# A change to a kernel

A Trainium2 kernel in raw Bass. Each change is traced through the code before it is run; then its result is given, and at the end why.

## The inputs

From the reference program:

~~~python
kernel_name = 'mk_prb_d1_jaxref_r4_4ffff2'
~~~

The reference program's inputs, by name, type and shape:

~~~text
L0_attn_x: float32 [16, 512, 256]
L0_attn_log_lambda: float32 [64]
L0_attn_B_w: float32 [64, 256]
L0_attn_C_w: float32 [256, 64]
L0_attn_D_skip: float32 [256]
L0_attn_ssm_norm_w: float32 [256]
L0_attn_ffn_norm_w: float32 [256]
L0_attn_w1: float32 [688, 256]
L0_attn_w2: float32 [256, 688]
L0_attn_w3: float32 [688, 256]
L0_ffn_gate_w: float32 [32, 256]
L0_ffn_gate_bias: float32 [32]
L0_ffn_w_gate: float32 [32, 128, 256]
L0_ffn_w_up: float32 [32, 128, 256]
L0_ffn_w_down: float32 [32, 256, 128]
L0_ffn_sh_gate: float32 [256, 256]
L0_ffn_sh_up: float32 [256, 256]
L0_ffn_sh_down: float32 [256, 256]
~~~

## The kernel

This version passes the check below. Parts that the changes do not touch are left out, as marked.

~~~python
from contextlib import ExitStack
import concourse.bass as bass
from concourse import mybir
P = 128
F32 = mybir.dt.float32
BF16 = mybir.dt.bfloat16
U32 = mybir.dt.uint32
ALU = mybir.AluOpType
ACT = mybir.ActivationFunctionType
AX_X = mybir.AxisListType.X
ds = bass.ds
D = 256
DC = D // P
N_STATE = 64
D_FF = 688
FT = -(-D_FF // P)
E = 32
NG = 8
# ... lines 19 to 22 left out
SHARED = 256
# ... lines 24 to 26 left out
ACCS = 4
ROW = D + 2
WEXP = 3 * D
GT = 4
G = GT * P
def is_(i, n):
    return isinstance(i, int) and i == n
class Steps:
    def __init__(self, eng, sem):
        self.eng, self.sem, self.base, self.n = eng, sem, 0, 0
    def done(self, ins):
        ins.then_inc(self.sem, 1)
        self.n += 1
    def wait(self):
        self.eng.wait_ge(self.sem, self.base + self.n)
    def enter(self, i, per):
        self.start = (self.base, self.n, per)
        self.base, self.n = self.base + self.n + i * per, 0
    def leave(self, count):
        base, n, per = self.start
        assert self.n == per, (self.n, per)
        self.base, self.n = base + n + count * per, 0
def build(nc, x, log_lambda, BT, CT, D_skip, ssm_w, ssm_w_col, ffn_w_col, w13T, w2T, gateT, gate_bias, wexp,
          shguT, shdT, out):
    T = x.shape[0]
    NT = T // P
    GROUPS = T // G
    NTILE = T * K // P + E
    NSLOT = NTILE * P
    PAIRS = NTILE // 2
    RING = 8
    CH = FT + SHARED // P
# ... lines 59 to 66 left out
    sorted_rows = nc.dram_tensor("sorted_rows", [NSLOT + P, ROW], F32).ap()
    accs = [nc.dram_tensor(f"acc{a}", [T + P, D], F32).ap() for a in range(ACCS)]
    tile_expert_dram = nc.dram_tensor("tile_expert_dram", [P * TE_C], U32).ap()
    with ExitStack() as ctx:
        def sb(name, shape, dt=F32):
            return ctx.enter_context(nc.sbuf_tensor(name, shape, dt))
        def sem(name):
            return ctx.enter_context(nc.semaphore(name))
        big = sb("big", [P, E * WEXP])
        xs = big[:, 0:NT * D].rearrange("p (t d) -> p t d", d=D)
# ... lines 77 to 80 left out
        w13 = sb("w13", [P, 2, DC, D_FF])
        w2 = sb("w2", [P, FT, D])
        shgu = sb("shgu", [P, 2, DC, SHARED])
        shd = sb("shd", [P, SHARED // P, D])
        bT = sb("bT", [P, DC, N_STATE])
        cT = sb("cT", [N_STATE, D])
        gT = sb("gT", [P, DC, E])
        skip_w = sb("skip_w", [P, D])
        ssmw_row = sb("ssmw_row", [P, D])
        ssmw_col = sb("ssmw_col", [P, DC])
        ffnw_col = sb("ffnw_col", [P, DC])
        bias_row = sb("bias_row", [P, E])
        loglam = sb("loglam", [N_STATE, 1])
        lam = sb("lam", [N_STATE, 1])
        ident = sb("ident", [P, P])
        before = sb("before", [P, P], BF16)
# ... lines 97 to 100 left out
        rms_eps = sb("rms_eps", [P, 1])
        stage = sb("stage", [P, K, ROW])
        stage_idx = sb("stage_idx", [P, K], U32)
        meta = sb("meta", [P, 3, K // 2, E])
        eq, eq_w, eq_s = (meta[:, j, :, :] for j in range(3))
        pad_row = sb("pad_row", [P, ROW])
        pad_starts = sb("pad_starts", [P, E], U32)
        bn6 = sb("bn6", [P, 2, GT, 6])
        mv4 = sb("mv4", [P, 2, GT, 2])
        mv = sb("mv", [P, NT, 2])
        rstd = sb("rstd", [P, NT])
        nmr = sb("nmr", [P, NT])
        rinv = sb("rinv", [P, NT])
# ... lines 114 to 117 left out
        arena = sb("arena", [P, 13824])
        at = [0]
        def take(n):
# ... lines 121 to 129 stand in the diff
        restart_et = sb("restart_et", [P, 512], BF16)
        work = stage[:, :, :].rearrange("p k w -> p (k w)")[:, 0:W]
        sel = sb("sel", [P, W])[:, :]
        logits, masked = tables[:, 0, :], tables[:, 0, :]
        scores = tables[:, 1, :]
# ... lines 135 to 141 left out
        gs_tg, rank_tg, beats_tg = (a.rearrange("p (t g) -> p t g", g=NG) for a in (gs, rank, beats))
        flat_meta = meta[:, :, :, :].rearrange("p a k e -> p (a k e)")
        ne, ntf, endt, base, nt_f, ones_e, full_f = (flat_meta[:, j * E:(j + 1) * E] for j in range(7))
        nt_u, full_u = nt_f.bitcast(U32), full_f.bitcast(U32)
        full = flat_meta[:, 7 * E:8 * E]
        den = flat_meta[:, 8 * E:8 * E + NT]
        te_cmp = sel[:, 0:TE_C * E].rearrange("p (c e) -> p c e", e=E)
        te_f = sel[:, TE_C * E:TE_C * E + TE_C]
        tile_i = sb("tile_i", [P, TE_C], U32)
# ... lines 151 to 179 stand in the diff
        dve_step = sem("dve_step")
# ... lines 181 to 198 stand in the diff
        routing_done = sem("routing_done")
        te_ready = sem("te_ready")
        te_stored = sem("te_stored")
        te_loaded = sem("te_loaded")
        lam_ready = sem("lam_ready")
        xn_ready = sem("xn_ready")
# ... lines 205 to 218 left out
        h_made = sem("h_made")
        down_ready = sem("down_ready")
        part_ready = sem("part_ready")
        part_stored = [sem(f"part_stored{j}") for j in range(2)]
# ... lines 223 to 237 left out
        ey_stored = [sem(f"ey_stored{j}") for j in range(RING)]
        f_loaded = [sem(f"f_loaded{j}") for j in range(4)]
# ... lines 240 to 246 stand in the diff
        LATE_HALVES = [7, 8, 9]
        def staged(g, halves):
            if isinstance(g, int) and not FIRST <= g <= LAST:
# ... lines 250 to 252 left out
        def apart(eng, *waits):
            values = [v if isinstance(v, int) else eng.to_reg(v) for _, v in waits]
            eng.wait_ge(consts_made, 1)
            for (s, _), v in zip(waits, values):
                eng.wait_ge(s, v)
        def groups(eng, body, step=None, per=0):
            for g in range(3):
                body(g, g % 2)
            with eng.Fori(0, (GROUPS - 6) // 2) as it:
                if step:
                    step.enter(it, per)
                for j in range(2):
                    body(2 * it + 3 + j, 1 - j)
                if step:
# ... lines 267 to 275 stand in the diff
                for j in range(4):
                    body(4 * it + j, j)
                if step:
                    step.leave(GROUPS // 4 - 2)
            for g in range(GROUPS - 4, GROUPS):
                body(g, g % 4)
        def first_apart(eng, count, body):
            body(0)
            with eng.Fori(1, count) as i:
                body(i)
        def pairs(eng, body):
            for n in range(1, RING):
                body(n, n)
            with eng.Fori(0, PAIRS // RING - 2) as it:
                for q in range(RING):
# ... lines 291 to 296 stand in the diff
                for j in range(4):
                    if not is_(it, 0):
                        sp.wait_ge(x_loaded[j], 16 * it)
# ... lines 300 to 320 stand in the diff
                sp.dma_start(tile_expert_dram.rearrange("(p c) -> p c", c=TE_C), te_u[:, :]).then_inc(te_stored, 16)
# ... lines 322 to 333 stand in the diff
                    lo = (LAST - FIRST) * BATCH * D
                    sp.dma_start(big[:, lo:], wexp[:, lo:]).then_inc(wexp_loaded, 16)
                elif not isinstance(g, int) or FIRST <= g < LAST:
                    sp.wait_ge(stage_x[1], BATCH * (g + (1 - FIRST)))
                    sp.dma_start(big[:, ds((g - FIRST) * BATCH * D, BATCH * D)],
                                 wexp[:, ds((g - FIRST) * BATCH * D, BATCH * D)]).then_inc(wexp_loaded, 16)
# ... lines 340 to 347 stand in the diff
                        sp.wait_ge(ey_stored[q], 32 * it)
                    sp.dma_start(rows[q], sorted_rows[ds((RING * it + q) * 2 * P, 2 * P), :]
                                 .rearrange("(s p) w -> p s w", p=P)).then_inc(rows_loaded[q], 16)
            first_apart(sp, PAIRS // RING, load_rows)
            for q in range(RING):
                sp.wait_ge(ey_stored[q], 32 * (PAIRS // RING))
            def load_sums(it):
                for q in range(4):
                    if not is_(it, 0):
                        sp.wait_ge(f_summed[q], it)
# ... lines 358 to 362 left out
        def _(pool):
            step = Steps(pool, pool_step)
# ... lines 365 to 376 left out
            step.wait()
            nc.gpsimd.affine_select(out=ident[:, :], in_=ident[:, :], compare_op=ALU.not_equal, fill=1.0, base=0,
                                    pattern=[[-1, P]], channel_multiplier=1)
            nc.gpsimd.affine_select(out=before[:, :], in_=before[:, :], compare_op=ALU.is_gt, fill=0.0, base=0,
                                    pattern=[[1, P]], channel_multiplier=-1)
            nc.gpsimd.memset(restart_te.rearrange("p (t e) -> p t e", e=E)[:, :, 0:1], 0.0)
# ... lines 383 to 389 stand in the diff
                    for k in range(K // 2 * half, K // 2 * (half + 1)):
                        pool.indirect_dma_start(
                            out=sorted_rows, out_offset=bass.IndirectOffsetOnAxis(ap=stage_idx[:, k:k + 1], axis=0),
                            in_=stage[:, k, :], in_offset=None).then_inc(scattered[half], 16)
            first_apart(pool, NT, scatter_tile)
            pool.wait_ge(accs_zeroed, 16 * (ACCS + (ACCS - 1) * GROUPS))
            pool.wait_ge(part_stored[0], 16 * GROUPS // 2)
            pool.wait_ge(part_stored[1], 16 * GROUPS // 2)
            def add_results(it):
                for q in range(RING):
                    waits = [(ey_act, RING * it + (q + 1)), (ey_dve, RING * it + (q + 1))]
                    if q >= 2:
                        waits.append((ey_stored[q - 2], 32 * it + 32))
                    elif not is_(it, 0):
                        waits.append((ey_stored[q + RING - 2], 32 * it))
                    apart(pool, *waits)
                    for s in range(2):
                        pool.indirect_dma_start(
                            out=accs[(2 * q + s) % ACCS],
                            out_offset=bass.IndirectOffsetOnAxis(ap=rows[q].bitcast(U32)[:, s, D:D + 1], axis=0),
                            in_=ey[q][:, s, :], in_offset=None, compute_op=ALU.add).then_inc(ey_stored[q], 16)
            first_apart(pool, PAIRS // RING, add_results)
# ... lines 412 to 460 stand in the diff
                    last = nc.scalar.activation(xT[:, c, :], ps[:, c, :], ACT.Copy)
                last.then_inc(xT_ready, 1)
            def rms_z(n):
# ... lines 464 to 467 left out
                step.wait()
# ... lines 469 to 475 left out
            def gate_tile(g, s):
                act.wait_ge(gu_ready, CH * g + s + 1)
                if not is_(g, 0) or s >= 2:
                    act.wait_ge(h_made, CH * g + s - 1)
                m = f_rows(s)
                nc.scalar.activation(gate[s % 2][0:m, :], ps[0:m, 2 + 2 * (s % 2), :], ACT.Silu
                                     ).then_inc(gate_ready, 1)
            def stage_half(i, half):
                if is_(i, 0):
                    act.wait_ge(routing_done, 1)
                else:
                    apart(act, (scattered[half], 16 * (K // 2) * i))
                nc.scalar.activation(stage[:, K // 2 * half:K // 2 * (half + 1), 0:D],
                                     xs[:, ds(i, 1), :].to_broadcast([P, K // 2, D]), ACT.Identity,
                                     bias=nmr[:, ds(i, 1)], scale=rstd[:, ds(i, 1)]).then_inc(stage_x[half], 1)
# ... lines 491 to 504 stand in the diff
                for i, half in staged(g, LATE_HALVES):
                    stage_half(i, half)
# ... lines 507 to 512 stand in the diff
            def rT_copy(n, par):
                act.wait_ge(rposed, n + 1)
                nc.scalar.activation(rT[par], ps[:, par, :], ACT.Copy).then_inc(rT_ready, 1)
            def e_gate(n, par):
# ... lines 517 to 534 left out
            with act.Fori(0, FN // 4) as it:
                for q in range(4):
                    act.wait_ge(f_summed[q], it + 1)
# ... lines 538 to 542 left out
        def _(dve):
            step = Steps(dve, dve_step)
            tt, tsc = nc.vector.tensor_tensor, nc.vector.tensor_scalar
            def do(ins):
                step.done(ins)
                step.wait()
            def a0_stats(g, j):
                dve.wait_ge(x_loaded[j], 16 * (g // 4 + 1) if isinstance(g, int) else 4 * (g - j) + 16)
                for t in range(GT):
                    last = nc.vector.bn_stats(bn6[:, j % 2, t, :], xs[:, ds(g * GT + t, 1), :]
                                              .rearrange("p t d -> p (t d)"))
                step.done(last)
                apart(dve, (dve_step, step.base + step.n))
                for t in range(GT):
# ... lines 557 to 588 stand in the diff
                v = [sc.rearrange("p (n j) -> p n j", j=EG)[:, :, j] for j in range(EG)]
                tt(hi01, v[0], v[1], ALU.max)
# ... lines 591 to 609 stand in the diff
                      beats.unsqueeze(2).to_broadcast([P, NT * NG, EG]), ALU.mult))
            def r_top8(s):
                for j in range(2 * GT):
                    last = nc.vector.max(max8[:, s % 2, j, :], masked_te[:, 2 * GT * s + j, :])
                do(last)
                for j in range(2 * GT):
                    t = 2 * GT * s + j
                    last = nc.vector.match_replace(repl_te[:, t, :], max8[:, s % 2, j, :], masked_te[:, t, :], -1e30)
                step.done(last)
            def r_select():
                step.wait()
                tt(sel, repl, masked, ALU.not_equal).then_inc(sel_ready, 1)
            def r_order():
                dve.wait_ge(sel_ready, 1)
                do(nc.vector.tensor_tensor_scan(work, restart_te, sel, 0.0, ALU.mult, ALU.add))
                do(nc.vector.scalar_tensor_tensor(order_te, sel_te, -101.0, work_te, ALU.mult, ALU.add))
            def r_slots(b):
                r = slice(512 * b, 512 * (b + 1))
                dve.wait_ge(ranks_ready, b + 1)
                do(nc.vector.tensor_tensor_scan(work[:, r], restart_et[:, :], ps[:, 6, :], 0.0, ALU.mult, ALU.add))
                do(nc.vector.tensor_copy(ne[:, b * 512 // NT:(b + 1) * 512 // NT],
                                         work[:, r].rearrange("p (e t) -> p e t", t=NT)[:, :, NT - 1]))
                do(tt(work[:, r], work[:, r], ps[:, 6, :], ALU.subtract))
                tt(work[:, r], work[:, r], ps[:, 7, :], ALU.add).then_inc(ranks_used, 1)
            def r_bases():
# ... lines 635 to 638 left out
                do(tsc(full_u, full_u, P.bit_length() - 1, None, ALU.logical_shift_right))
                nc.vector.memset(ones_e, 1.0)
                nc.vector.tensor_copy(full, full_u)
                do(nc.vector.tensor_copy(ntf, nt_u))
# ... lines 643 to 649 stand in the diff
                      base.unsqueeze(2).to_broadcast([P, E, NT]), ALU.add))
            def r_weights():
                do(tt(weight_te, scores_te, sel_te, ALU.mult))
            def r_weight_sums():
                do(nc.vector.tensor_reduce(den, weight_te, AX_X, ALU.add))
                do(tsc(den, den, 1e-20, None, ALU.add))
                do(nc.vector.reciprocal(den, den))
                do(tsc(den, den, ROUTE_SCALE, None, ALU.mult))
            def r_weight_table():
                do(tt(weight_te, weight_te, den.unsqueeze(2).to_broadcast([P, NT, E]), ALU.mult))
            def r_tile_experts():
# ... lines 661 to 663 left out
                do(nc.vector.tensor_reduce(te_f, te_cmp, AX_X, ALU.add))
                do(tsc(te_f, te_f, float(E - 1), float(WEXP), ALU.min, ALU.mult))
                do(nc.vector.tensor_copy(te_u[:, :], te_f))
                dve.sem_inc(te_ready, 1)
# ... lines 668 to 699 stand in the diff
                   rinv[:, ds(n * GT, GT)].unsqueeze(2).to_broadcast([P, GT, N_STATE]), ALU.mult
                   ).then_inc(bu_scaled, 1)
# ... lines 702 to 705 left out
            def make_x1(n, par):
# ... lines 707 to 717 left out
                dve.wait_ge(part_stored[par], 8 * (n - par))
# ... lines 719 to 725 left out
            def h_tile(g, s):
                m = f_rows(s)
                dve.wait_ge(gate_ready, CH * g + s + 1)
                tt(h[0:m, s, :], gate[s % 2][0:m, :], ps[0:m, 3 + 2 * (s % 2), :], ALU.mult).then_inc(h_made, 1)
            def stage_meta_half(i, half):
# ... lines 731 to 734 left out
                else:
                    dve.wait_ge(scattered[half], 16 * (K // 2) * i)
# ... lines 737 to 742 left out
                with nc.allow_low_precision(reason="one term of each sum isn't zero, an integer below 2**24"):
                    nc.vector.tensor_reduce(stage_idx[:, ks], eq_s, AX_X, ALU.add
                                            ).then_inc(stage_meta[half], 1)
            def finish_part(g, par):
                dve.wait_ge(down_ready, g + 1)
                for b in range(2):
                    last = tt(part[par][:, 2 * b:2 * b + 2, :], part[par][:, 2 * b:2 * b + 2, :],
                              ps[:, 6 + b, :].rearrange("p (t d) -> p t d", d=D), ALU.add)
                last.then_inc(part_ready, 1)
            def dve_group(g, par):
                more = not is_(g, GROUPS - 1)
# ... lines 754 to 760 stand in the diff
                    if more and s == 2:
                        bu_scale(g + 1)
                    if more and s == 3:
                        scan(g + 1)
                    if more and s == 4:
                        make_x1(g + 1, 1 - par)
                if more:
                    make_z(g + 1)
                route_late(g)
# ... lines 770 to 783 stand in the diff
                dve.wait_ge(eg_ready, n + 1)
                tt(eh[par], eg[par], ps[:, 2 + par, :].rearrange("p (s u i) -> p s u i", s=2, u=2)[:, :, 1, :],
                   ALU.mult).then_inc(eh_ready, 1)
# ... lines 787 to 790 left out
            def ehT_copy(n, par):
                dve.wait_ge(ehposed, n + 1)
                nc.vector.tensor_copy(ehT[par], ps[:, 4 + par, 0:2 * P]).then_inc(ehT_ready, 1)
# ... lines 794 to 801 left out
            def sum_accs(it):
                for q in range(4):
                    y = f_in[q]
                    dve.wait_ge(f_loaded[q], 16 * ACCS * (it + 1))
                    tt(y[0], y[0], y[1], ALU.add)
                    do(tt(y[2], y[2], y[3], ALU.add))
                    if not is_(it, 0):
                        dve.wait_ge(f_stored[q], 16 * it)
                    tt(f_out[q], y[0], y[2], ALU.add).then_inc(f_summed[q], 1)
            sum_accs(0)
            with dve.Fori(1, FN // 4) as it:
                step.enter(it - 1, 4)
                sum_accs(it)
                step.leave(FN // 4 - 1)
        @block.tensor
# ... lines 817 to 823 stand in the diff
                                  ident[:, :])
# ... lines 825 to 843 stand in the diff
                    pe.wait_ge(part_ready, 1)
                else:
                    pe.wait_ge(ranks_used, b)
                mm(ps[:, 6, :], ones_bf[:, :], sel_et[:, 512 * b:512 * (b + 1)], start=True, stop=True)
                mm(ps[:, 7, :], before[:, :], sel_et[:, 512 * b:512 * (b + 1)], start=True, stop=True
                   ).then_inc(ranks_ready, 1)
# ... lines 850 to 873 left out
            def gu_product(g, s):
                if not is_(g, 0) or s >= 2:
                    pe.wait_ge(h_made, CH * g + s - 1)
                m = f_rows(s)
                src = xT if s < 2 else zT
                w = shgu if s < 2 else w13
                lo = P * (s if s < 2 else s - 2)
                for u in range(2):
                    for c in range(DC):
                        last = mm(ps[0:m, 2 + 2 * (s % 2) + u, :], w[:, u, c, lo:lo + m], src[:, c, :],
                                  start=c == 0, stop=c == DC - 1)
                last.then_inc(gu_ready, 1)
            def down_product(g):
                pe.wait_ge(h_made, CH * (g + 1) - 1)
                if not is_(g, 0):
                    pe.wait_ge(part_ready, g)
                for t in range(GT):
                    for s in range(CH):
                        m = f_rows(s)
                        if t == 0 and s == CH - 1:
                            pe.wait_ge(h_made, CH * (g + 1))
                        w = shd[:, s, :] if s < 2 else w2[0:m, s - 2, :]
                        last = mm(ps[:, 6 + t // 2, (t % 2) * D:(t % 2 + 1) * D], h[0:m, s, t * P:(t + 1) * P], w,
                                  start=s == 0, stop=s == CH - 1)
                last.then_inc(down_ready, 1)
# ... lines 899 to 907 stand in the diff
                        transpose_group(g + 1, xn, xn_ready, xposed)
                    if more and s == 2:
# ... lines 910 to 912 left out
                    if more and s == 4:
                        y_product(g + 1)
# ... lines 915 to 926 stand in the diff
                pe.wait_ge(rows_loaded[q], 16 // RING * (n - q) + 16)
                for s in range(2):
                    for c in range(DC):
# ... lines 930 to 1010 left out
~~~

## The check

Each version is built for the chip and then run in the instruction-level simulator with its race detector on. The run must end, and the outputs must be finite and agree with the reference within bounds. A version can fail by a data race, a semaphore race, a deadlock, NaN or inf, wrong values, a read of memory that it has not written, or a refusal by the build. The simulator fills memory that was never written with NaN and refuses most reads of bytes that still belong to an earlier tile.

## Change 1, to the kernel above

~~~diff
--- before.py
+++ after.py
@@ -121,9 +121,25 @@
             at[0] += n
             assert at[0] <= 13824
             return arena[:, at[0] - n:at[0]]
+        xn = take(GT * D).rearrange("p (t d) -> p t d", d=D)
+        xT = take(DC * G).rearrange("p (c n) -> p c n", c=DC)
+        bu = take(GT * N_STATE).rearrange("p (t n) -> p t n", n=N_STATE)
+        hs = take(G)[0:N_STATE, :]
+        lam_b = take(G)[0:N_STATE, :]
+        x1 = take(GT * D).rearrange("p (t d) -> p t d", d=D)
+        z = take(GT * D).rearrange("p (t d) -> p t d", d=D)
+        at_zT = at[0]
+        zT = take(DC * G).rearrange("p (c n) -> p c n", c=DC)
+        at_h = at[0]
+        h = take(CH * G).rearrange("p (f n) -> p f n", n=G)
+        gate = [take(G) for _ in range(2)]
+        at_part = at[0]
+        part = [take(GT * D).rearrange("p (t d) -> p t d", d=D) for _ in range(2)]
+        at[0] = at_h
         a0_xn = [take(GT * D).rearrange("p (t d) -> p t d", d=D) for _ in range(2)]
         a0_xT = [take(DC * G).rearrange("p (c n) -> p c n", c=DC) for _ in range(2)]
-        a0_sq = [take(GT * D).rearrange("p (t d) -> p t d", d=D) for _ in range(2)]
+        a0_lT = [take(G)[0:E, :] for _ in range(2)]
+        assert at[0] <= at_part
         spare = big[:, NT * D + 3 * W:]
         sel_et = spare[:, 0:W // 2].bitcast(BF16)
         restart_te = spare[:, W // 2:W].bitcast(BF16)
@@ -151,29 +167,23 @@
         tile_f = sb("tile_f", [P, TE_C])
         max8 = sb("max8", [P, 2, GT * 2, K])
         at[0] = 0
-        xn = take(GT * D).rearrange("p (t d) -> p t d", d=D)
-        xT = take(DC * G).rearrange("p (c n) -> p c n", c=DC)
-        zT = take(DC * G).rearrange("p (c n) -> p c n", c=DC)
-        bu = take(GT * N_STATE).rearrange("p (t n) -> p t n", n=N_STATE)
-        hs = take(G)[0:N_STATE, :]
-        lam_b = take(G)[0:N_STATE, :]
-        x1 = take(GT * D).rearrange("p (t d) -> p t d", d=D)
-        z = take(GT * D).rearrange("p (t d) -> p t d", d=D)
-        part = [take(GT * D).rearrange("p (t d) -> p t d", d=D) for _ in range(2)]
-        h = take(CH * G).rearrange("p (f n) -> p f n", n=G)
-        gate = [take(G) for _ in range(2)]
-        at[0] = 0
         rows = [take(2 * ROW).rearrange("p (s w) -> p s w", w=ROW) for _ in range(RING)]
         rT = [take(2 * D) for _ in range(2)]
+        assert at[0] <= at_zT
+        at[0] = at_zT
         eg = [take(2 * INNER).rearrange("p (s i) -> p s i", i=INNER) for _ in range(2)]
         eh = [take(2 * INNER).rearrange("p (s i) -> p s i", i=INNER) for _ in range(2)]
+        assert at[0] <= at_h
+        at[0] = at_h
         ehT = [take(2 * P) for _ in range(2)]
         ey = [take(2 * D).rearrange("p (s d) -> p s d", d=D) for _ in range(RING)]
+        assert at[0] <= at_part
         at[0] = 0
         f_in = [[big[:, (ACCS * q + a) * FW:(ACCS * q + a + 1) * FW] for a in range(ACCS)] for q in range(4)]
         f_out = [take(FW) for _ in range(4)]
         ps = ctx.enter_context(nc.psum_tensor("ps", [P, 8, 512], F32))
         x_loaded = [sem(f"x_loaded{j}") for j in range(4)]
+        router_loaded = sem("router_loaded")
         consts_loaded = sem("consts_loaded")
         consts_made = sem("consts_made")
         pool_step = sem("pool_step")
@@ -181,18 +191,25 @@
         act_step = sem("act_step")
         var_ready = sem("var_ready")
         std_ready = sem("std_ready")
-        a0_xn_ready = sem("a0_xn_ready")
-        a0_xn_free = sem("a0_xn_free")
+        nmr_ready = sem("nmr_ready")
+        a0_xn_dve = sem("a0_xn_dve")
+        a0_xn_act = sem("a0_xn_act")
         a0_xposed = sem("a0_xposed")
         a0_xT_ready = sem("a0_xT_ready")
+        a0_products_ready = sem("a0_products_ready")
+        a0_lT_ready = sem("a0_lT_ready")
         a0_logits_ready = sem("a0_logits_ready")
+        logits_kept = sem("logits_kept")
+        ms_x_ready = sem("ms_x_ready")
         scores_ready = sem("scores_ready")
         rms_x_ready = sem("rms_x_ready")
-        weights_folded = sem("weights_folded")
+        bT_folded = sem("bT_folded")
+        w13_folded = sem("w13_folded")
         sel_ready = sem("sel_ready")
         sel_et_ready = sem("sel_et_ready")
         starts_ready = sem("starts_ready")
         padded = sem("padded")
+        padded_by_pool = sem("padded_by_pool")
         accs_zeroed = sem("accs_zeroed")
         ranks_used = sem("ranks_used")
         ranks_ready = sem("ranks_ready")
@@ -240,7 +257,7 @@
         f_summed = [sem(f"f_summed{j}") for j in range(4)]
         f_stored = [sem(f"f_stored{j}") for j in range(4)]
         block = ctx.enter_context(nc.Block())
-        CONSTS = 14
+        CONSTS = 13
         def f_rows(s):
             return P if s < CH - 1 else D_FF - (FT - 1) * P
         HALVES = {0: [0], 1: [1], 3: [2], 4: [3], 5: [4], 6: [5], 7: [6]}
@@ -267,9 +284,12 @@
                     step.leave((GROUPS - 6) // 2)
             for g in range(GROUPS - 3, GROUPS):
                 body(g, g % 2)
-        def quads(eng, body, step=None, per=0):
-            for g in range(4):
-                body(g, g)
+        LEAD = 3
+        def exists(g):
+            return not isinstance(g, int) or 0 <= g < GROUPS
+        def a0_groups(eng, body, step=None, per=0):
+            for g in range(-LEAD, 4):
+                body(g, g % 4)
             with eng.Fori(1, GROUPS // 4 - 1) as it:
                 if step:
                     step.enter(it - 1, per)
@@ -291,6 +311,12 @@
                     body(RING * it + RING + q, q)
             for q in range(RING):
                 body(PAIRS - RING + q, q)
+        def store_padding(eng, half, done):
+            eng.wait_ge(starts_ready, 1)
+            eng.wait_ge(padded, 16)
+            with eng.Fori(0, E // 2) as e:
+                start = eng.value_load(pad_starts[0:1, ds(e + half * (E // 2), 1)], min_val=0, max_val=NSLOT)
+                eng.dma_start(sorted_rows[ds(start, P), :], pad_row[:, :]).then_inc(done, 16)
         @block.sync
         def _(sp):
             def load_x(it):
@@ -300,21 +326,29 @@
                     sp.dma_start(xs[:, ds((4 * it + j) * GT, GT), :],
                                  x[ds((4 * it + j) * G, G), :].rearrange("(t p) d -> p t d", p=P)
                                  ).then_inc(x_loaded[j], 16)
-            first_apart(sp, GROUPS // 4, load_x)
+            load_x(0)
+            for dst, src in ((bT[:, :, :], BT), (ssmw_col[:, :], ssm_w_col),
+                             (skip_w[:, :], D_skip.partition_broadcast(P)),
+                             (ssmw_row[:, :], ssm_w.partition_broadcast(P)),
+                             (loglam[:, :], log_lambda.rearrange("(n a) -> n a", a=1)),
+                             (bias_row[:, :], gate_bias.partition_broadcast(P)),
+                             (cT[:, :], CT), (ffnw_col[:, :], ffn_w_col),
+                             (shgu[:, :, :, :], shguT), (w13[:, :, :, :], w13T),
+                             (w2[:, 0:FT - 1, :], w2T[0:(FT - 1) * P, :].rearrange("(f p) d -> p f d", p=P)),
+                             (w2[0:D_FF - (FT - 1) * P, FT - 1, :], w2T[(FT - 1) * P:, :]),
+                             (shd[:, :, :], shdT)):
+                sp.dma_start(dst, src).then_inc(consts_loaded, 16)
+            with sp.Fori(1, GROUPS // 4) as it:
+                load_x(it)
             sp.wait_ge(consts_made, 1)
             sp.dma_start(sorted_rows[T * K:NSLOT, :].rearrange("(t p) w -> p t w", p=P),
                          pad_row[:, :].unsqueeze(1).to_broadcast([P, E, ROW])).then_inc(padded, 16)
             for acc in accs:
                 sp.dma_start(acc[T:, :], pad_row[:, 0:D]).then_inc(accs_zeroed, 16)
-            def store_padding():
-                sp.wait_ge(starts_ready, 1)
-                sp.wait_ge(padded, 16)
-                with sp.Fori(0, E) as e:
-                    start = sp.value_load(pad_starts[0:1, ds(e, 1)], min_val=0, max_val=NSLOT)
-                    sp.dma_start(sorted_rows[ds(start, P), :], pad_row[:, :]).then_inc(padded, 16)
             def zero_accs(g):
-                for acc in accs[1:]:
-                    sp.dma_start(acc[ds(g * G, G), :].rearrange("(t p) d -> p t d", p=P),
+                for a in range(1, ACCS):
+                    sp.wait_ge(h_made, CH * g + 2 * a)
+                    sp.dma_start(accs[a][ds(g * G, G), :].rearrange("(t p) d -> p t d", p=P),
                                  pad_row[:, 0:D].unsqueeze(1).to_broadcast([P, GT, D])).then_inc(accs_zeroed, 16)
             def turn_tile_experts():
                 sp.wait_ge(te_ready, 1)
@@ -322,12 +356,13 @@
                 sp.wait_ge(te_stored, 16)
                 sp.dma_start(te_row[:, :], tile_expert_dram.rearrange("(a n) -> a n", a=1)).then_inc(te_loaded, 16)
             def store_part(g, par):
+                zero_accs(g)
+                if is_(g, 1):
+                    store_padding(sp, 0, padded)
                 sp.wait_ge(part_ready, g + 1)
                 sp.dma_start(accs[0][ds(g * G, G), :].rearrange("(t p) d -> p t d", p=P), part[par]
                              ).then_inc(part_stored[par], 16)
-                zero_accs(g)
-                if is_(g, 0):
-                    store_padding()
+                if is_(g, 1):
                     turn_tile_experts()
                 if is_(g, LAST):
                     sp.wait_ge(stage_x[1], NT)
@@ -340,8 +375,7 @@
             groups(sp, store_part)
             sp.wait_ge(scattered[0], 16 * (K // 2) * NT)
             sp.wait_ge(scattered[1], 16 * (K // 2) * NT)
-            sp.wait_ge(part_stored[0], 16 * GROUPS // 2)
-            sp.wait_ge(part_stored[1], 16 * GROUPS // 2)
+            sp.wait_ge(h_made, CH * GROUPS)
             def load_rows(it):
                 for q in range(RING):
                     if not is_(it, 0):
@@ -383,7 +417,9 @@
             nc.gpsimd.memset(restart_et[:, :].rearrange("p (e t) -> p e t", t=NT)[:, :, 0:1], 0.0)
             nc.gpsimd.iota(pad_row[:, D:D + 1].bitcast(U32), pattern=[[0, 1]], base=T, channel_multiplier=1
                            ).then_inc(consts_made, 1)
-            pool.wait_ge(padded, 16 * (E + 1))
+            store_padding(pool, 1, padded_by_pool)
+            pool.wait_ge(padded_by_pool, 16 * (E // 2))
+            pool.wait_ge(padded, 16 * (E // 2 + 1))
             def scatter_tile(i):
                 for half in range(2):
                     apart(pool, (stage_x[half], i + 1), (stage_meta[half], i + 1))
@@ -412,49 +448,46 @@
         @block.scalar
         def _(act):
             step = Steps(act, act_step)
-            for dst, src in ((gT[:, :, :], gateT), (bias_row[:, :], gate_bias.partition_broadcast(P)),
-                             (bT[:, :, :], BT), (cT[:, :], CT), (skip_w[:, :], D_skip.partition_broadcast(P)),
-                             (ssmw_row[:, :], ssm_w.partition_broadcast(P)), (ssmw_col[:, :], ssm_w_col),
-                             (ffnw_col[:, :], ffn_w_col), (loglam[:, :], log_lambda.rearrange("(n a) -> n a", a=1)),
-                             (w13[:, :, :, :], w13T),
-                             (w2[:, 0:FT - 1, :], w2T[0:(FT - 1) * P, :].rearrange("(f p) d -> p f d", p=P)),
-                             (w2[0:D_FF - (FT - 1) * P, FT - 1, :], w2T[(FT - 1) * P:, :]),
-                             (shgu[:, :, :, :], shguT), (shd[:, :, :], shdT)):
-                act.dma_start(dst, src).then_inc(consts_loaded, 16)
+            act.dma_start(gT[:, :, :], gateT).then_inc(router_loaded, 16)
             act.wait_ge(consts_made, 1)
             def a0_std(g):
                 act.wait_ge(var_ready, g + 1)
                 nc.scalar.activation(rstd[:, ds(g * GT, GT)], mv[:, ds(g * GT, GT), 1], ACT.Sqrt, bias=ln_eps[:, :]
                                      ).then_inc(std_ready, 1)
+            def a0_normalise(g, par):
+                apart(act, (nmr_ready, g + 1))
+                for t in range(GT // 2, GT):
+                    i = g * GT + t
+                    last = nc.scalar.activation(a0_xn[par][:, t, :], xs[:, ds(i, 1), :].rearrange("p t d -> p (t d)"),
+                                                ACT.Identity, bias=nmr[:, ds(i, 1)], scale=rstd[:, ds(i, 1)])
+                last.then_inc(a0_xn_act, 1)
             def a0_copy(g, par):
                 act.wait_ge(a0_xposed, g + 1)
                 for c in range(DC):
                     last = nc.scalar.activation(a0_xT[par][:, c, :], ps[:, 2 * par + c, :], ACT.Copy)
                 last.then_inc(a0_xT_ready, 1)
-                for t in range(GT):
-                    last = nc.scalar.activation(a0_sq[par][:, t, :], a0_xn[par][:, t, :], ACT.Square,
-                                                accum_out=rinv[:, ds(g * GT + t, 1)])
-                last.then_inc(a0_xn_free, 1)
-            def a0_evacuate(g, par):
+            def a0_copy_products(g, par):
+                act.wait_ge(a0_products_ready, g + 1)
+                nc.scalar.activation(a0_lT[par], ps[0:E, 4 + par, :], ACT.Copy).then_inc(a0_lT_ready, 1)
+            def a0_keep_logits(g, par):
                 act.wait_ge(a0_logits_ready, g + 1)
-                nc.scalar.activation(logits[:, ds(g * GT * E, GT * E)], ps[:, 4 + par, 0:GT * E], ACT.Copy
-                                     ).then_inc(act_step, 1)
+                nc.scalar.activation(logits[:, ds(g * GT * E, GT * E)], ps[:, 6 + par, 0:GT * E], ACT.Copy
+                                     ).then_inc(logits_kept, 1)
             def act_a0(g, j):
-                if not is_(g, GROUPS - 1):
-                    a0_std(g + 1)
-                a0_copy(g, j % 2)
-                if not is_(g, 0):
-                    a0_evacuate(g - 1, (j + 1) % 2)
-            a0_std(0)
-            quads(act, act_a0)
-            a0_evacuate(GROUPS - 1, 1)
-            step.n += GROUPS
-            step.wait()
-            act.wait_ge(consts_loaded, 16 * CONSTS)
-            nc.scalar.activation(rinv[:, :], rinv[:, :], ACT.Sqrt, bias=rms_eps[:, :], scale=1.0 / D
-                                 ).then_inc(rms_x_ready, 1)
-            nc.scalar.activation(scores, logits, ACT.Sigmoid).then_inc(scores_ready, 1)
-            nc.scalar.activation(lam[:, :], loglam[:, :], ACT.Sigmoid).then_inc(lam_ready, 1)
+                if exists(g + 1):
+                    a0_copy(g + 1, (j + 1) % 2)
+                if exists(g + 3):
+                    a0_std(g + 3)
+                if exists(g):
+                    a0_copy_products(g, j % 2)
+                if exists(g + 2):
+                    a0_normalise(g + 2, j % 2)
+                if exists(g - 1):
+                    a0_keep_logits(g - 1, (j + 1) % 2)
+            a0_groups(act, act_a0)
+            act.wait_ge(ms_x_ready, 1)
+            nc.scalar.activation(rinv[:, :], rinv[:, :], ACT.Sqrt, bias=rms_eps[:, :]).then_inc(rms_x_ready, 1)
+            a0_keep_logits(GROUPS - 1, 1)
             def xT_copy(n):
                 act.wait_ge(xposed, n + 1)
                 for c in range(DC):
@@ -491,14 +524,15 @@
             def act_group(g, par):
                 more = not is_(g, GROUPS - 1)
                 for s in range(CH):
-                    gate_tile(g, s)
+                    if not is_(g, 0) or s >= 2:
+                        gate_tile(g, s)
                     if more and s == CH - 1:
                         rms_z(g + 1)
                     if more and s == 1:
                         xT_copy(g + 1)
                     for i, half in staged(g, HALVES.get(s, [])):
                         stage_half(i, half)
-                    if is_(g, 0) and s == CH - 1:
+                    if is_(g, 1) and s == 0:
                         act.wait_ge(sel_ready, 1)
                         nc.scalar.activation(sel_et.rearrange("p (e t) -> p t e", t=NT), sel_te, ACT.Copy
                                              ).then_inc(sel_et_ready, 1)
@@ -507,6 +541,12 @@
                 if more:
                     zT_copy(g + 1)
             xT_copy(0)
+            act.wait_ge(consts_loaded, 16 * CONSTS)
+            nc.scalar.activation(lam[:, :], loglam[:, :], ACT.Sigmoid).then_inc(lam_ready, 1)
+            act.wait_ge(logits_kept, GROUPS)
+            nc.scalar.activation(scores, logits, ACT.Sigmoid).then_inc(scores_ready, 1)
+            gate_tile(0, 0)
+            gate_tile(0, 1)
             rms_z(0)
             zT_copy(0)
             groups(act, act_group, step, 2)
@@ -557,32 +597,29 @@
                     last = nc.vector.bn_aggr(mv4[:, j % 2, t, :], bn6[:, j % 2, t, :])
                 do(last)
                 nc.vector.tensor_copy(mv[:, ds(g * GT, GT), :], mv4[:, j % 2, :, :]).then_inc(var_ready, 1)
-            def normalise(dst, g):
-                for t in range(GT):
+            def normalise(dst, g, tiles):
+                for t in range(tiles):
                     i = g * GT + t
                     last = tsc(dst[:, t, :], xs[:, ds(i, 1), :].rearrange("p t d -> p (t d)"),
                                rstd[:, ds(i, 1)], nmr[:, ds(i, 1)], ALU.mult, ALU.add)
                 return last
-            def dve_a0(g, j):
-                if not is_(g, GROUPS - 1):
-                    a0_stats(g + 1, (j + 1) % 4)
+            def a0_normalise(g, par):
                 of_g = ds(g * GT, GT)
                 dve.wait_ge(std_ready, g + 1)
                 do(nc.vector.reciprocal(rstd[:, of_g], rstd[:, of_g]))
                 do(nc.vector.scalar_tensor_tensor(nmr[:, of_g], mv[:, of_g, 0], -1.0, rstd[:, of_g],
                                                   ALU.mult, ALU.mult))
+                dve.sem_inc(nmr_ready, 1)
                 if not isinstance(g, int) or g >= 2:
-                    dve.wait_ge(a0_xn_free, g - 1)
-                normalise(a0_xn[j % 2], g).then_inc(a0_xn_ready, 1)
-            a0_stats(0, 0)
-            quads(dve, dve_a0, step, 16)
-            dve.wait_ge(consts_loaded, 16 * CONSTS)
-            for c in range(DC):
-                tsc(bT[:, c, :], bT[:, c, :], ssmw_col[:, c:c + 1], None, ALU.mult)
-                for m in range(2):
-                    tsc(w13[:, m, c, :], w13[:, m, c, :], ffnw_col[:, c:c + 1], None, ALU.mult)
-            tt(skip_w[:, :], skip_w[:, :], ssmw_row[:, :], ALU.mult).then_inc(weights_folded, 1)
-            def r_groups():
+                    dve.wait_ge(a0_xposed, g - 1)
+                normalise(a0_xn[par], g, GT // 2).then_inc(a0_xn_dve, 1)
+            def dve_a0(g, j):
+                if exists(g + 3):
+                    a0_stats(g + 3, (j + 3) % 4)
+                if exists(g + 2):
+                    a0_normalise(g + 2, j % 2)
+            a0_groups(dve, dve_a0, step, 16)
+            def r_pairs():
                 dve.wait_ge(scores_ready, 1)
                 do(tt(sc.rearrange("p (t e) -> p t e", e=E), scores_te,
                       bias_row[:, :].unsqueeze(1).to_broadcast([P, NT, E]), ALU.add))
@@ -591,19 +628,19 @@
                 tt(lo01, v[0], v[1], ALU.min)
                 tt(hi23, v[2], v[3], ALU.max)
                 do(tt(lo23, v[2], v[3], ALU.min))
+            def r_groups():
                 tt(gs, hi01, hi23, ALU.max)
                 do(tt(lo01, lo01, lo23, ALU.max))
                 do(tt(hi01, hi01, hi23, ALU.min))
                 do(tt(hi01, hi01, lo01, ALU.max))
                 do(tt(gs, gs, hi01, ALU.add))
-            def r_ranks():
                 for g in range(NG):
                     last = nc.vector.memset(rank_tg[:, :, g:g + 1], float(NG - 1 - g))
                 do(last)
-                for s in range(1, NG):
-                    do(tt(beats_tg[:, :, 0:NG - s], gs_tg[:, :, 0:NG - s], gs_tg[:, :, s:NG], ALU.is_ge))
-                    do(tt(rank_tg[:, :, s:NG], rank_tg[:, :, s:NG], beats_tg[:, :, 0:NG - s], ALU.add))
-                    do(tt(rank_tg[:, :, 0:NG - s], rank_tg[:, :, 0:NG - s], beats_tg[:, :, 0:NG - s], ALU.subtract))
+            def r_ranks(s):
+                do(tt(beats_tg[:, :, 0:NG - s], gs_tg[:, :, 0:NG - s], gs_tg[:, :, s:NG], ALU.is_ge))
+                do(tt(rank_tg[:, :, s:NG], rank_tg[:, :, s:NG], beats_tg[:, :, 0:NG - s], ALU.add))
+                do(tt(rank_tg[:, :, 0:NG - s], rank_tg[:, :, 0:NG - s], beats_tg[:, :, 0:NG - s], ALU.subtract))
             def r_mask():
                 do(tsc(beats, rank, float(TOP_GROUPS), None, ALU.is_lt))
                 do(tt(masked.rearrange("p (n j) -> p n j", j=EG), sc.rearrange("p (n j) -> p n j", j=EG),
@@ -643,7 +680,7 @@
                 do(nc.vector.tensor_tensor_scan(endt, ones_e, ntf, 0.0, ALU.mult, ALU.add))
                 do(tt(base, endt, ntf, ALU.subtract))
                 do(tt(full, full, base, ALU.add))
-                tsc(base, base, float(P), None, ALU.mult)
+                do(tsc(base, base, float(P), None, ALU.mult))
                 tsc(pad_starts[:, :], full, float(P), None, ALU.mult).then_inc(starts_ready, 1)
             def r_slot_table():
                 do(tt(slot_te.rearrange("p t e -> p e t"), work.rearrange("p (e t) -> p e t", t=NT),
@@ -668,32 +705,34 @@
                 dve.sem_inc(routing_done, 1)
             def route(g, s):
                 if is_(g, 0):
-                    r_top8(s)
+                    if s == 0:
+                        r_groups()
+                    elif s < CH - 1:
+                        r_ranks(s)
+                    else:
+                        r_ranks(s)
+                        r_mask()
                 elif is_(g, 1):
-                    if s < 4:
-                        r_slots(s)
-                    elif s == 4:
+                    if s == 1:
+                        r_order()
+                    elif 2 <= s < 6:
+                        r_slots(s - 2)
+                    elif s == 6:
                         r_bases()
-                    elif s == 5:
+                    elif s == 7:
                         r_slot_table()
-                    elif s == 6:
-                        r_weights()
-                    elif s == 7:
-                        r_weight_sums()
             def route_late(g):
                 if is_(g, 0):
+                    for s in range(NT // (2 * GT)):
+                        r_top8(s)
                     r_select()
-                    r_order()
                 elif is_(g, 1):
+                    r_weights()
+                    r_weight_sums()
                     r_weight_table()
                     r_tile_experts()
-            dve.wait_ge(lam_ready, 1)
-            do(nc.vector.memset(lam_b, 1.0))
-            tsc(lam_b, lam_b, lam[:, :], None, ALU.mult)
-            dve.wait_ge(rms_x_ready, 1)
-            do(nc.vector.reciprocal(rinv[:, :], rinv[:, :]))
             def a1_norm(n):
-                normalise(xn, n).then_inc(xn_ready, 1)
+                normalise(xn, n, GT).then_inc(xn_ready, 1)
             def bu_scale(n):
                 dve.wait_ge(bu_ready, n + 1)
                 tt(bu, ps[:, 0, 0:GT * N_STATE].rearrange("p (t n) -> p t n", n=N_STATE),
@@ -754,7 +793,8 @@
                 if more:
                     a1_norm(g + 1)
                 for s in range(CH):
-                    h_tile(g, s)
+                    if not is_(g, 0) or s >= 2:
+                        h_tile(g, s)
                     route(g, s)
                     for i, half in staged(g, HALVES.get(s, [])):
                         stage_meta_half(i, half)
@@ -770,14 +810,29 @@
                 for i, half in staged(g, LATE_HALVES):
                     stage_meta_half(i, half)
                 finish_part(g, par)
-            dve.wait_ge(a0_xn_free, GROUPS)
             a1_norm(0)
-            r_groups()
+            do(tt(rinv[:, :], mv[:, :, 1], rstd[:, :], ALU.mult))
+            tt(rinv[:, :], rinv[:, :], rstd[:, :], ALU.mult).then_inc(ms_x_ready, 1)
+            dve.wait_ge(consts_loaded, 16 * CONSTS)
+            for c in range(DC):
+                last = tsc(bT[:, c, :], bT[:, c, :], ssmw_col[:, c:c + 1], None, ALU.mult)
+            last.then_inc(bT_folded, 1)
+            nc.vector.memset(lam_b, 1.0)
+            do(tt(skip_w[:, :], skip_w[:, :], ssmw_row[:, :], ALU.mult))
+            dve.wait_ge(rms_x_ready, 1)
+            do(nc.vector.reciprocal(rinv[:, :], rinv[:, :]))
             bu_scale(0)
+            dve.wait_ge(lam_ready, 1)
+            do(tsc(lam_b, lam_b, lam[:, :], None, ALU.mult))
             scan(0)
-            r_ranks()
+            for c in range(DC):
+                for m in range(2):
+                    last = tsc(w13[:, m, c, :], w13[:, m, c, :], ffnw_col[:, c:c + 1], None, ALU.mult)
+            last.then_inc(w13_folded, 1)
             make_x1(0, 0)
-            r_mask()
+            h_tile(0, 0)
+            h_tile(0, 1)
+            r_pairs()
             make_z(0)
             groups(dve, dve_group, step, 2 * (4 * BATCH + 3))
             def e_hidden(n, par):
@@ -817,7 +872,8 @@
         def _(pe):
             mm, tp = nc.tensor.matmul, nc.tensor.transpose
             def a0_transpose(g, par):
-                pe.wait_ge(a0_xn_ready, g + 1)
+                pe.wait_ge(a0_xn_dve, g + 1)
+                pe.wait_ge(a0_xn_act, g + 1)
                 for c in range(DC):
                     for t in range(GT):
                         last = tp(ps[:, 2 * par + c, t * P:(t + 1) * P], a0_xn[par][:, t, c * P:(c + 1) * P],
@@ -825,19 +881,25 @@
                 last.then_inc(a0_xposed, 1)
             def a0_router(g, par):
                 pe.wait_ge(a0_xT_ready, g + 1)
+                for c in range(DC):
+                    last = mm(ps[0:E, 4 + par, :], gT[:, c, :], a0_xT[par][:, c, :], start=c == 0, stop=c == DC - 1)
+                last.then_inc(a0_products_ready, 1)
+            def a0_logits(g, par):
+                apart(pe, (a0_lT_ready, g + 1))
                 for t in range(GT):
-                    for c in range(DC):
-                        last = mm(ps[:, 4 + par, t * E:(t + 1) * E], a0_xT[par][:, c, t * P:(t + 1) * P],
-                                  gT[:, c, :], start=c == 0, stop=c == DC - 1)
+                    last = tp(ps[:, 6 + par, t * E:(t + 1) * E], a0_lT[par][:, t * P:(t + 1) * P], ident[0:E, 0:E])
                 last.then_inc(a0_logits_ready, 1)
             pe.wait_ge(consts_made, 1)
-            pe.wait_ge(consts_loaded, 16 * CONSTS)
+            pe.wait_ge(router_loaded, 16)
             def pe_a0(g, j):
-                if not is_(g, GROUPS - 1):
+                if exists(g + 1):
                     a0_transpose(g + 1, (j + 1) % 2)
-                a0_router(g, j % 2)
-            a0_transpose(0, 0)
-            quads(pe, pe_a0)
+                if exists(g):
+                    a0_router(g, j % 2)
+                if exists(g - 1):
+                    a0_logits(g - 1, (j + 1) % 2)
+            a0_groups(pe, pe_a0)
+            a0_logits(GROUPS - 1, 1)
             def rank_product(b):
                 if b == 0:
                     pe.wait_ge(sel_et_ready, 1)
@@ -899,9 +961,10 @@
             def pe_group(g, par):
                 more = not is_(g, GROUPS - 1)
                 for s in range(CH):
-                    gu_product(g, s)
-                    if is_(g, 1) and s < 4:
-                        rank_product(s)
+                    if not is_(g, 0) or s >= 2:
+                        gu_product(g, s)
+                    if is_(g, 1) and 2 <= s < 6:
+                        rank_product(s - 2)
                     if s == 1:
                         pe.wait_ge(zT_ready, g + 1)
                     if more and s == 1:
@@ -915,12 +978,15 @@
                 down_product(g)
                 if more:
                     transpose_group(g + 1, z, z_ready, zposed)
-            pe.wait_ge(weights_folded, 1)
-            pe.wait_ge(scores_ready, 1)
             transpose_group(0, xn, xn_ready, xposed)
+            pe.wait_ge(bT_folded, 1)
+            pe.wait_ge(consts_loaded, 16 * CONSTS)
             bu_product(0)
+            gu_product(0, 0)
             bu_transpose(0)
+            gu_product(0, 1)
             y_product(0)
+            pe.wait_ge(w13_folded, 1)
             transpose_group(0, z, z_ready, zposed)
             groups(pe, pe_group)
             def r_transpose(n, q):
~~~

### Trace

1. Hunks, in order.
 - Arena: A1 buffers move before the A0 overlays; `a0_sq` goes, `a0_lT` comes; the expert buffers are re-placed under asserts.
 - Semaphores: `router_loaded`, `nmr_ready`, `a0_xn_dve`, `a0_xn_act`, `a0_products_ready`, `a0_lT_ready`, `logits_kept`, `ms_x_ready`, `bT_folded`, `w13_folded` and `padded_by_pool`; `CONSTS` becomes 13.
 - `quads` becomes `a0_groups` with `LEAD = 3`; `store_padding` is split between SP and Pool.
 - SP: constants load after `load_x(0)`; `zero_accs` is paced by `h_made`; padding moves to g=1; the wait before `load_rows` becomes `h_made`.
 - Pool stores half of the padding.
 - ACT: half of the normalise, the product copy, logits in banks 6/7, and a new prologue.
 - DVE: half of the normalise, rinv from the variance, routing spread over groups 0 and 1, and a new prologue.
 - PE: router transposed (M=32), `a0_logits`, rank products at s=2..5, and a prologue with `gu_product(0, 0..1)`.

2. Sizes. `r_slots` has four 512-wide blocks, so W=2048, NT=64, GROUPS=16, CH=8. In fp32 words: xn 0, xT 1024, bu 2048, hs 2304, lam_b 2816, x1 3328, z 4352, zT 5376, h 6400, gate 10496, part 11520..13568, within 13824. Overlays: a0_xn 6400, a0_xT 8448, a0_lT 10496..11520, which equals `at_part`. Rows end at 4128 and rT at 5152, below 5376. WEXP=768 fits INNER=128, so eg and eh end at 6400. ehT and ey end at 11008. Every printed assert holds. Any `take` in unprinted lines 135-141 cannot be checked.

3. Lead-in of `a0_groups`. Bodies run g=-3..3, then 4..11 in the loop, then 12..15. `(-3) % 4` is 1, so slots agree. In the loop g+3 is at most 14, so `exists` returning True is correct. `a0_stats` at g=4it+1 handles 4it+4 with j=0, and waits 4*(4it+4)+16 = 16it+32, which is load it+2 of that slot. That is the right one. DVE steps per group are 2+2, times four = 16, matching the `per` argument.

4. Can A0 deadlock? PE at g transposes g+1, routes g, then does logits g-1. The transpose needs ACT's normalise(g+1), in ACT body g-1, after `a0_copy_products(g - 1)`, which needs PE's router(g-1) from PE body g-1. ACT `a0_copy(g + 1)` needs that transpose in PE body g. DVE's normalise(g+2) needs `std_ready` g+3, given in ACT body g-1. All edges point back. The last logits need `a0_lT_ready` 16, from ACT body 15, and PE runs them after the loop. No cycle.

5. A0 buffer reuse. a0_xn: DVE waits `a0_xposed, g - 1`, the transpose of g-2; ACT writes g+2 after `a0_copy(g + 1)` saw `a0_xposed` g+2. a0_xT: `a0_copy(g+1)` follows transpose g+1, which PE issues after router(g-1), and matmuls complete in program order, as the Trainium skill's TensorE page states. a0_lT: copy_products(g) waits for router(g), after logits(g-2). Banks 4/5: router(g) follows logits(g-2), which waited `a0_lT_ready` g-1. Banks 6/7: logits(g-1) waits for copy_products(g-1) on ACT, queued after keep_logits(g-3); the PSUM page of the Trainium skill calls ScalarE's queue strict FIFO.

6. Does ACT read rstd and nmr too early? Both DVE operations go through `do`, which waits on `dve_step`, and only then `dve.sem_inc(nmr_ready, 1)`. The sequencer increment therefore comes after completion. xs is covered through DVE's `x_loaded` wait.

7. Operands. Products: gT [128,32] stationary, a0_xT [128,512] moving, output 32 partitions in one bank. `tp` takes [32,128] with `ident[0:E, 0:E]` and gives [128,32] at column t*32. Both are legal. The variance form of rinv is var*rstd^2, the mean square of the zero-mean normalised row, so dropping `scale=1.0 / D` agrees.

8. Constants. The SP list has 13 entries, and gT has its own `router_loaded`. PE waits for that before A0 and for all 13 before `bu_product(0)`; DVE waits before the folds and `bias_row`; ACT waits before lam. `w13_folded` is awaited before z transposes, ahead of any w13 product. skip_w is used only on DVE and its fold goes through `do`.

9. Prologue order. The removed `a0_xn_free` wait guarded xn, which no longer overlaps A0. `h_tile(0, 0)` writes words 6400..6912, old a0_xn[0]; it waits `gate_ready` 1, from ACT after `gu_ready` 1, from PE after all transposes. `gate[0]` overwrites a0_lT[0], and logits are likewise earlier on PE. `gu_product(0,0)` uses banks 2,3 (a0_copy(15) was awaited by router(15)); `gu_product(0,1)` uses 4,5 (`a0_lT_ready` 16 was awaited). `down_product(0)` uses 6,7 after `h_made`, which follows ACT's keep_logits(15). DVE waits `scores_ready` in `r_pairs`, given before ACT's gate tiles; ACT's `rms_z(0)` needs only x1, made earlier. This closes without a cycle, apart from hidden waits in left-out lines, such as 464-467 and 850-873.

10. Routing. Ranks s=1..7 run in route(0,1..7), and the mask at s=7. The eight `r_top8` calls cover 64 tiles, then `r_select`. At g=1 ACT copies sel at s=0; PE rank_product(0) at s=2 waits for it and `part_ready` 1, and DVE's `r_slots(0)` follows h_tile(1,2). rank_product(1) waits `ranks_used` 1. bu_transpose(2) waits for bu_scale, queued after r_slots(0), whose rank product precedes it on PE. Are banks 6,7 still being read when `down_product(1)` starts? It waits `h_made` 15, h_tile(1,6), after `r_slots(3)` at s=5 on DVE.
 The new `do` on base serves `r_slot_table`.

11. Padding. `padded` gets 16, then SP's 16 more after SP has itself seen 16, so Pool's wait for 16 cannot be met by later stores. The totals are 16*17 and 16*16, both awaited before scatter. Pool and SP could overlap only if expert 15's count were a multiple of 128, as its padding tile would then start expert 16's; both write the same row, and the data decides it. That risk is small.
 SP blocks at g=1 on `starts_ready`, given at DVE s=6; before that DVE needs `part_stored[0]` 16 for make_x1(2), already issued in store_part(0). The te wait comes after part 1's store, and `te_ready` precedes `part_ready` 2.

12. Dropped `part_stored` wait on SP. Rows land in 0..4128, over xn..x1, all consumed before `h_made` 128. part is disjoint, and Pool still waits both `part_stored` before adding to accs. ey over h: PE has passed down_product(15). Banks 2..5 are free through `h_made`. Expert writes to 6,7, presumably the down products, depend on `ehT_ready`, which DVE gives after finish_part(15); those PE lines are not printed.

13. Weighing. No printed line yields a fault. The riskiest access is `load_rows` and the expert PE work beside the last `finish_part`, closed by `sp.wait_ge(h_made, CH * GROUPS)` with DVE's queue order. Remaining doubt lies in unprinted scratch aliases and the two-queue padding. The forecast is a pass.

Verdict before the run: it passes the check (chance of passing: 77 in 100).

### Result

The version passed the check.

## Why change 1 passed

A near version failed with a data race:

~~~text
RaceCondition: Single-core race (core 0)
READ(meta) without proper synchronization with prior op WRITE(meta) which is DVE instruction #488, but this READ is only synchronized with DVE instructions through #487.
Prior Instruction I-3068 : DVE TensorScalarPtr wait:S[dve_step]>=142 out=[dt.float32@meta_set+96:[[384, 128], [1, 32]]] in=[dt.float32@meta_set+96:[[384, 128], [1, 32]], 128] op0=AluOpType.mult reverse0=False op1=AluOpType.bypass reverse1=False apply_transpose=False is_tensor_scalar_addr=False is_scalar_tensor_tensor=False is_tensor_tensor_scan=False negate_second_output=False 
[cut]
~~~

From that version to this one:

~~~diff
--- before.py
+++ after.py
@@ -210,4 +210,5 @@
         starts_ready = sem("starts_ready")
         padded = sem("padded")
+        padded_by_pool = sem("padded_by_pool")
         accs_zeroed = sem("accs_zeroed")
         ranks_used = sem("ranks_used")
@@ -311,10 +312,10 @@
             for q in range(RING):
                 body(PAIRS - RING + q, q)
-        def store_padding(eng, half):
+        def store_padding(eng, half, done):
             eng.wait_ge(starts_ready, 1)
             eng.wait_ge(padded, 16)
             with eng.Fori(0, E // 2) as e:
                 start = eng.value_load(pad_starts[0:1, ds(e + half * (E // 2), 1)], min_val=0, max_val=NSLOT)
-                eng.dma_start(sorted_rows[ds(start, P), :], pad_row[:, :]).then_inc(padded, 16)
+                eng.dma_start(sorted_rows[ds(start, P), :], pad_row[:, :]).then_inc(done, 16)
         @block.sync
         def _(sp):
@@ -358,5 +359,5 @@
                 zero_accs(g)
                 if is_(g, 1):
-                    store_padding(sp, 0)
+                    store_padding(sp, 0, padded)
                 sp.wait_ge(part_ready, g + 1)
                 sp.dma_start(accs[0][ds(g * G, G), :].rearrange("(t p) d -> p t d", p=P), part[par]
@@ -417,6 +418,7 @@
             nc.gpsimd.iota(pad_row[:, D:D + 1].bitcast(U32), pattern=[[0, 1]], base=T, channel_multiplier=1
                            ).then_inc(consts_made, 1)
-            store_padding(pool, 1)
-            pool.wait_ge(padded, 16 * (E + 1))
+            store_padding(pool, 1, padded_by_pool)
+            pool.wait_ge(padded_by_pool, 16 * (E // 2))
+            pool.wait_ge(padded, 16 * (E // 2 + 1))
             def scatter_tile(i):
                 for half in range(2):
@@ -679,5 +681,5 @@
                 do(tt(base, endt, ntf, ALU.subtract))
                 do(tt(full, full, base, ALU.add))
-                tsc(base, base, float(P), None, ALU.mult)
+                do(tsc(base, base, float(P), None, ALU.mult))
                 tsc(pad_starts[:, :], full, float(P), None, ALU.mult).then_inc(starts_ready, 1)
             def r_slot_table():
~~~

The place that could most easily have broken is `base`, one of the fields packed into `meta`. `r_bases` scales it in place, and `r_slot_table` reads it through `base.unsqueeze(2)`. Change 1 moves these to s == 6 and s == 7 of group 1. The printed code between them has the `pad_starts` write and `h_tile(1, 7)`, whose wait is on `gate_ready`, not on `dve_step`.

The line that keeps it right is `do(tsc(base, base, float(P), None, ALU.mult))`: `do` increments `dve_step` and waits for it before the next DVE instruction.

The near version had the bare `tsc`. Its message names a write at `meta_set+96`, 32 elements, multiplied by 128. That is `base`, field 3 of width E = 32. The write is DVE instruction #488, and the read is synchronised only through #487. The message cuts off the reader; `r_slot_table` is likely.

The kernel before change 1 also had the bare `tsc`, at s == 4 with its reader at s == 5. `make_x1(g + 1, 1 - par)` stood between them and likely waited on a DVE step, but that part of its body is left out.

The message decides the case. The Trainium skill's VectorE page also says the DRAIN does not make a same-engine read-after-write safe. It says too that one intervening DVE op removed the stale read, so harm on a chip from the near version is unclear (not run).

The trace in hindsight. The forecast was right. The deciding point is the last sentence of step 10, "The new `do` on base serves `r_slot_table`". It names the right line and reader, but does not trace why the move from s == 4 and s == 5 now needs it. Step 13 ranks a different access, `load_rows`, as riskiest.

The arena offsets, the 13 constants, `h_made` 15 and the `padded` totals recount correctly.

Step 8's "used only on DVE" for skip_w, step 9 on `rms_z(0)`, step 10 on what `bu_transpose` waits for and step 12's "presumably" rest on left-out lines. The pass settles the doubts about unprinted scratch aliases and two-queue padding for the simulator's inputs only.

To carry over. When a same-engine producer and consumer move to new places in a schedule, check which step wait now lies between them, since work that stood between them before may have supplied it.
